# A change to a kernel

A Trainium2 kernel in raw Bass. Each change is traced through the code before it is run; then its result is given, and at the end why.

## The inputs

From the reference program:

~~~python
kernel_name = 'mk_macaron_d4_jaxref_r8_b2e1d4'
~~~

The reference program's inputs, by name, type and shape:

~~~text
L0_attn_hidden: float32 [8, 256, 128]
L0_attn_norm1_w: float32 [128]
L0_attn_norm2_w: float32 [128]
L0_attn_g_wq: float32 [128, 128]
L0_attn_g_kv_down: float32 [128, 32]
L0_attn_g_k_up: float32 [32, 32]
L0_attn_g_v_up: float32 [32, 32]
L0_attn_g_wo: float32 [128, 128]
L0_attn_l_wq: float32 [128, 128]
L0_attn_l_wk: float32 [128, 32]
L0_attn_l_wv: float32 [128, 32]
L0_attn_l_wo: float32 [128, 128]
L0_ffn_ln1_g: float32 [128]
L0_ffn_ln1_b: float32 [128]
L0_ffn_w1: float32 [512, 128]
L0_ffn_b1: float32 [512]
L0_ffn_ln2_g: float32 [512]
L0_ffn_ln2_b: float32 [512]
L0_ffn_w2: float32 [128, 512]
L0_ffn_b2: float32 [128]
L1_attn_W_in: float32 [384, 128]
L1_attn_W_out: float32 [128, 192]
L1_attn_A_log: float32 [192, 8]
L1_attn_B: float32 [192, 8]
L1_attn_C: float32 [192, 8]
L1_attn_ln_in_g: float32 [128]
L1_attn_ln_in_b: float32 [128]
L1_attn_ln_out_g: float32 [128]
L1_attn_ln_out_b: float32 [128]
L1_ffn_gate_w: float32 [8, 128]
L1_ffn_experts_gate_up: float32 [8, 352, 128]
L1_ffn_experts_down: float32 [8, 128, 176]
L1_ffn_shared_gate_w: float32 [352, 128]
L1_ffn_shared_up_w: float32 [352, 128]
L1_ffn_shared_down_w: float32 [128, 352]
L1_ffn_shared_expert_gate_w: float32 [1, 128]
L2_attn_w_qs: float32 [128, 1024]
L2_attn_w_ks: float32 [128, 1024]
L2_attn_w_vs: float32 [128, 1024]
L2_attn_w_rel_pos_k: float32 [192, 1024]
L2_attn_rel_embed_bias: float32 [1, 8, 1, 128]
L2_attn_rel_pos_bias: float32 [1, 8, 1, 128]
L2_attn_w_out: float32 [1024, 128]
L2_attn_b_out: float32 [128]
L2_ffn_Wg: float32 [128, 8]
L2_ffn_bg: float32 [8]
L2_ffn_W1: float32 [8, 128, 512]
L2_ffn_b1: float32 [8, 512]
L2_ffn_W2: float32 [8, 512, 128]
L2_ffn_b2: float32 [8, 128]
L3_attn_ln_g: float32 [128]
L3_attn_ln_b: float32 [128]
L3_attn_Wq: float32 [128, 128]
L3_attn_bq: float32 [128]
L3_attn_Wk: float32 [128, 128]
L3_attn_bk: float32 [128]
L3_attn_Wv: float32 [128, 128]
L3_attn_bv: float32 [128]
L3_ffn_w_shared_in: float32 [128, 256]
L3_ffn_w_shared_out: float32 [128, 128]
L3_ffn_w1_shared: float32 [128, 256]
L3_ffn_w2: float32 [8, 128, 128]
L3_ffn_w_gate: float32 [128, 8]
L3_ffn_gate_bias: float32 [8]
~~~

## The kernel

This version passes the check below. Parts that the changes do not touch are left out, as marked.

~~~python
import math
from contextlib import ExitStack
import numpy as np
import concourse.bass as bass
from concourse import mybir
F32 = mybir.dt.float32
F32R = mybir.dt.float32r
ALU = mybir.AluOpType
ACT = mybir.ActivationFunctionType
AX = mybir.AxisListType
P = 128
D = 128
NB = 8
SEQ = 256
PAIR = SEQ // P
NT = NB * PAIR
EPS = 1e-5
class Record:
    pass
def pipelined(eng, parts):
    first, last = min(ahead for ahead, part in parts), max(ahead for ahead, part in parts)
# ... lines 22 to 93 left out
def norm_power(nc, pool, m, nm, n):
    pool.wait_ge(nm.var_ready, n + 1)
    nc.gpsimd.tensor_tensor(nm.inv[:, :], nm.var[:, :], m.neg_half[:, 0:PAIR], ALU.pow).then_inc(nm.inv_ready, 1)
# ... lines 97 to 103 left out
def input_norm(nc, m):
    with ExitStack() as ctx:
# ... lines 106 to 118 left out
        def _(pool):
            pool.wait_ge(m.loaded["const"], m.total["const"])
            pipelined(pool, [(0, lambda u, n: norm_power(nc, pool, m, nms[u], n // 2))])
def ternary_weights(nc, m):
    with ExitStack() as ctx:
        sb = lambda name, shape: ctx.enter_context(nc.sbuf_tensor("tq_" + name, shape, F32))
        sem = lambda name: signal(nc, ctx, "tq_" + name)
# ... lines 126 to 128 left out
        part_ready, total_ready = sem("part_ready"), sem("total_ready")
# ... lines 130 to 164 left out
def ffn_ternary(nc, m, tag, issue_loads=None):
    HID, C = 512, 4
    with ExitStack() as ctx:
        sb = lambda name, shape: ctx.enter_context(nc.sbuf_tensor(f"{tag}_{name}", shape, F32))
        sem = lambda name: signal(nc, ctx, f"{tag}_{name}")
# ... lines 170 to 179 left out
        z_ready, xT_ready, hT_ready, h_ready = sem("z_ready"), sem("xT_ready"), sem("hT_ready"), sem("h_ready")
        hb_ready, g_ready, gn_ready = sem("hb_ready"), sem("g_ready"), sem("gn_ready")
        tr_ready, gT_ready, y_ready, y_used = sem("tr_ready"), sem("gT_ready"), sem("y_ready"), sem("y_used")
        block = ctx.enter_context(nc.Block())
        @block.tensor
        def _(pe):
            def turn_tokens(u, n):
                pe.wait_ge(z_ready, n + 1)
                for t in range(PAIR):
                    last = nc.tensor.transpose(ps_xT[:, t * P:(t + 1) * P], z[:, u, t, :], m.ident[:, :])
# ... lines 190 to 197 left out
            def turn_hidden(u, n):
                pe.wait_ge(gn_ready, n + 1)
                for t in range(PAIR):
                    for c in range(C):
                        last = nc.tensor.transpose(ps_g[:, t, c * P:(c + 1) * P], hid[:, u, t, c * P:(c + 1) * P],
                                                   m.ident[:, :])
                last.then_inc(tr_ready, 1)
            def result(u, n):
                pe.wait_ge(gT_ready, n + 1)
                pe.wait_ge(y_used, n + 1)
# ... lines 208 to 232 left out
        def _(dve):
            dve.sem_inc(y_used, 1)
# ... lines 235 to 247 left out
            def result_begin(u, n):
                dve.wait_ge(y_ready, n + 1)
                nc.vector.tensor_tensor(yb[:, :], ps_y, m.f0_b2[:, :], ALU.add).then_inc(y_used, 1)
# ... lines 251 to 257 left out
        def _(pool):
            power = lambda nm: lambda u, n: norm_power(nc, pool, m, nm, n)
# ... lines 260 to 264 left out
def route(nc, m, ctx, tag, w_gate, group, gate_bias=None, shared_gate=False, renormalise=False, bias2=None, split=False):
    E, E1 = 8, 9 if shared_gate else 8
    sb = lambda name, shape: ctx.enter_context(nc.sbuf_tensor(f"{tag}_{name}", shape, F32))
    sem = lambda name: signal(nc, ctx, f"{tag}_{name}")
# ... lines 269 to 276 left out
    tr_ready, xT_ready, lg_ready, sub_ready, exp_ready = (sem(k) for k in ("tr_ready", "xT_ready", "lg_ready", "sub_ready", "exp_ready"))
    gates_ready, gtr_ready, gT_ready, high_ready, low_ready = (
        sem(k) for k in ("gates_ready", "gtr_ready", "gT_ready", "high_ready", "low_ready"))
# ... lines 280 to 283 left out
    def tensor(pe):
        for q in range(4):
            for t in range(4):
                last = nc.tensor.transpose(m.psum[:, q, t * P:(t + 1) * P],
                                           m.XN[:, 2 * q + t // 2, (t % 2) * D:(t % 2 + 1) * D], m.ident[:, :])
# ... lines 289 to 298 left out
    def turn_gates(pe):
        pe.wait_ge(gates_ready, 1)
        nc.tensor.transpose(ps_gT, left[:, :, :].rearrange("p t e -> p (t e)"), m.ident[:, :]).then_inc(gtr_ready, 1)
        pe.wait_ge(gT_ready, 1)
    def scalar(act):
        nc.scalar.preload_act_table(ACT.Exp)
        for q in range(4):
            act.wait_ge(tr_ready, q + 1)
            nc.scalar.activation(XT[:, q * 512:(q + 1) * 512], m.psum[:, q, :], ACT.Copy).then_inc(xT_ready, 1)
            if split:
                nc.scalar.activation(m.XT_high[:, q * 512:(q + 1) * 512], m.psum[:, q, :], ACT.Copy).then_inc(high_ready, 1)
# ... lines 310 to 313 left out
    def vector(dve):
# ... lines 315 to 318 left out
        if split:
            for q in range(4):
                dve.wait_ge(high_ready, q + 1)
                part = slice(q * 512, (q + 1) * 512)
# ... lines 323 to 383 left out
def split_weights(nc, m, stack, group, raw):
    high, low = (stack.enter_context(nc.sbuf_tensor(f"{group}_{k}", raw.shape, F32R)) for k in ("high", "low"))
    with ExitStack() as ctx:
# ... lines 387 to 390 left out
        def _(act):
            act.wait_ge(m.loaded[group], m.total[group])
            for e in parts:
                nc.scalar.activation(high[:, e:e + 2, :], raw[:, e:e + 2, :], ACT.Copy).then_inc(high_ready, 1)
# ... lines 395 to 415 left out
def moe_gated(nc, m, tag, issue_loads=None):
    S, I2 = 10, 88
    with ExitStack() as ctx:
# ... lines 419 to 421 left out
        sem = lambda name: signal(nc, ctx, f"{tag}_{name}")
# ... lines 423 to 427 left out
        up_ready, silu_ready, hid_ready, y_ready, y_used = (sem(k) for k in ("up_ready", "silu_ready", "hid_ready", "y_ready", "y_used"))
# ... lines 429 to 432 left out
        def _(pe):
# ... lines 434 to 438 left out
            def step(n, e, last_step, has_prev):
# ... lines 440 to 444 left out
                pe.wait_ge(y_used, n * S + e + 1)
# ... lines 446 to 462 left out
        def _(dve):
            dve.sem_inc(y_used, 2)
            def add(n, e, last_step):
# ... lines 466 to 474 left out
                last.then_inc(y_used, 1)
# ... lines 476 to 498 left out
        def _(pool):
            with pool.Fori(0, NB) as n:
                norm_power(nc, pool, m, xn, n)
# ... lines 502 to 505 left out
def moe_gelu(nc, m, tag):
    S, C = 8, 4
    with ExitStack() as ctx:
# ... lines 509 to 512 left out
        sem = lambda name: signal(nc, ctx, f"{tag}_{name}")
# ... lines 514 to 517 left out
        up_ready, hid_ready, y_ready, y_used, bias_ready = (sem(k) for k in ("up_ready", "hid_ready", "y_ready", "y_used", "bias_ready"))
# ... lines 519 to 523 left out
        def _(pe):
# ... lines 525 to 529 left out
            def step(n, e, last_step, has_prev):
# ... lines 531 to 540 left out
                pe.wait_ge(y_used, n * S + e + 1)
# ... lines 542 to 561 left out
        def _(dve):
            dve.sem_inc(y_used, 2)
            def step(n, e, last_step, has_prev):
# ... lines 565 to 574 left out
                last.then_inc(y_used, 1)
# ... lines 576 to 585 left out
        def _(pool):
            with pool.Fori(0, NB) as n:
                norm_power(nc, pool, m, xn, n)
def moe_common(nc, m, tag):
    E = 8
    with ExitStack() as ctx:
        routing = route(nc, m, ctx, tag + "r", m.m3_gate[:, :], "m3", gate_bias=m.m3_gate_b[:, :])
        sb = lambda name, shape: ctx.enter_context(nc.sbuf_tensor(f"{tag}_{name}", shape, F32))
        sem = lambda name: signal(nc, ctx, f"{tag}_{name}")
# ... lines 595 to 600 left out
        up_ready, silu_ready, hid_ready, y_ready, shared_used, prod_ready, prod_used = (
            sem(k) for k in ("up_ready", "silu_ready", "hid_ready", "y_ready", "shared_used", "prod_ready", "prod_used"))
# ... lines 603 to 627 left out
        def _(act):
# ... lines 629 to 633 left out
            def gating(u, n):
                for t in range(PAIR):
                    act.wait_ge(y_ready, PAIR * n + t + 1)
                    act.wait_ge(prod_used, PAIR * n + t + 1)
                    for e in range(E):
                        last = nc.scalar.activation(prod[:, t, e, :], ps_y(t)[:, e * D:(e + 1) * D], ACT.Copy, scale=gates[:, u, t, e:e + 1])
# ... lines 640 to 666 left out
        def _(pool):
            with pool.Fori(0, NB) as n:
                norm_power(nc, pool, m, xn, n)
def state_space(nc, m, tag):
    I2, HALVES, S = 96, 2, 8
    GROUPS, PER = 6, 16
    CHUNK = 512
# ... lines 674 to 678 left out
    with ExitStack() as ctx:
        sb = lambda name, shape: ctx.enter_context(nc.sbuf_tensor(f"{tag}_{name}", shape, F32))
        sem = lambda name: signal(nc, ctx, f"{tag}_{name}")
        decay = sb("decay", [P, 2, HALVES * GROUPS])
        drive_w = sb("drive_w", [I2 + 2, HALVES, I2 * S])
        read_w = sb("read_w", [P, 2, HALVES, GROUPS, I2])
        shift = sb("shift", [I2, HALVES])
        rows_loaded, alog_loaded = sem("rows_loaded"), sem("alog_loaded")
        with ExitStack() as part:
            sbp = lambda name, shape: part.enter_context(nc.sbuf_tensor(f"{tag}p_{name}", shape, F32))
# ... lines 689 to 700 left out
            def _(pe):
                def turn(u, n):
                    pe.wait_ge(z_ready, n + 1)
                    for t in range(PAIR):
                        last = nc.tensor.transpose(ps_xT(u)[:, t * P:(t + 1) * P], z[:, u, t, :], m.ident[:, :])
# ... lines 706 to 735 left out
            def _(dve):
# ... lines 737 to 743 left out
                for c in range(HALVES):
                    nc.vector.tensor_tensor(drive_w[0:I2, c, :].rearrange("p (i s) -> p i s", s=S),
                                            m.ident[0:I2, 0:I2].unsqueeze(2).to_broadcast([I2, I2, S]),
# ... lines 747 to 773 left out
            def _(pool):
                with pool.Fori(0, NB) as n:
                    norm_power(nc, pool, m, zn, n)
        with ExitStack() as part:
            sbp = lambda name, shape: part.enter_context(nc.sbuf_tensor(f"{tag}s_{name}", shape, F32))
            semp = lambda name: signal(nc, part, f"{tag}s_{name}")
            RING = 3
            later = sbp("later", [P, CHUNK])
# ... lines 782 to 790 left out
            CHUNKS = HALVES * GROUPS * QUARTERS
            place = lambda k: (k // (GROUPS * QUARTERS), k // QUARTERS % GROUPS, k % QUARTERS)
            block = part.enter_context(nc.Block())
            @block.tensor
            def _(pe):
# ... lines 796 to 802 left out
                def read(k):
# ... lines 804 to 810 left out
                    last = nc.tensor.matmul(ps_y(q), read_w[:, 1, c, g, :], clamped[:, k % RING, :, 1],
                                            start=False, stop=(g == GROUPS - 1))
                    last.then_inc(states_used, 1)
                    if g == GROUPS - 1:
# ... lines 815 to 822 left out
            def _(act):
                act.wait_ge(later_ready, 1)
                def coefficients(j):
                    if j >= 2:
                        act.wait_ge(clamp_ready, QUARTERS * (j - 1))
                    nc.scalar.activation(linear_coef[:, j % 2, :], later[:, :], ACT.Copy, scale=decay[:, 0, j:j + 1])
                    nc.scalar.activation(clamp_coef[:, j % 2, :, 0], later[:, :], ACT.Copy, scale=decay[:, 1, j:j + 1]).then_inc(coef_ready, 1)
                def low(k):
                    act.wait_ge(linear_ready, k + 1)
                    nc.scalar.activation(bounds[:, k % RING, :, 0], bounds[:, k % RING, :, 1], ACT.Copy, scale=-1.0,
# ... lines 833 to 839 left out
                for k in range(CHUNKS + 3):
                    if k < CHUNKS:
                        low(k)
                    if k >= 3 and place(k - 3)[1] == GROUPS - 1:
                        move(k - 3)
                    if k % QUARTERS == QUARTERS - 1 and 1 < k // QUARTERS + 1 < HALVES * GROUPS:
                        coefficients(k // QUARTERS + 1)
            @block.vector
            def _(dve):
                nc.vector.memset(clamp_coef[:, :, :, 1], -1.0)
                nc.vector.memset(later[:, :], 1.0)
                nc.vector.drain()
                nc.vector.memset(later[:, :].rearrange("p (b t) -> p b t", t=SEQ)[:, :, 0:1], 0.0)
# ... lines 853 to 872 left out
            def _(pool):
                for c in range(HALVES):
                    nc.gpsimd.tensor_tensor(read_w[:, 0, c, :, :], m.a1_pick[:, :].rearrange("p (g i) -> p g i", g=GROUPS),
                                            m.a1_c_t[:, c * GROUPS:(c + 1) * GROUPS].unsqueeze(2).to_broadcast([P, GROUPS, I2]), ALU.mult)
# ... lines 877 to 879 left out
        with ExitStack() as part:
            sbp = lambda name, shape: part.enter_context(nc.sbuf_tensor(f"{tag}o_{name}", shape, F32))
# ... lines 882 to 924 left out
            def _(pool):
                with pool.Fori(0, NB) as n:
                    norm_power(nc, pool, m, on, n)
                    norm_power(nc, pool, m, xn, n)
# ... lines 929 to 946 left out
def grouped_attention(nc, m, tag, local):
    HEADS, KV, HD, GROUPS = 16, 4, 8, 8
    QK = HEADS + KV
    Q1 = 160 - P if local else P
    W0 = P + Q1
    W = W0 + P
    STRIP = 32
    w = m.a0l if local else m.a0g
    src = m.H1 if local else m.XN
    with ExitStack() as ctx:
        sb = lambda name, shape: ctx.enter_context(nc.sbuf_tensor(f"{tag}_{name}", shape, F32))
        sem = lambda name: signal(nc, ctx, f"{tag}_{name}")
# ... lines 959 to 966 left out
        kn = sb("kn", [P, PAIR, KV, HD])
        sbr = lambda name, shape: ctx.enter_context(nc.sbuf_tensor(f"{tag}_{name}", shape, F32R))
        qs, ks = sbr("qs", [P, PAIR, HEADS, 4 * HD]), sbr("ks", [P, PAIR, KV, 4 * HD])
        ident16, hidden = (ctx.enter_context(nc.sbuf_tensor(f"{tag}_{k}", [P, w], mybir.dt.bfloat16)) for k, w in (("ident16", P), ("hidden", W)))
        qT = sbr("qT", [P, 2, 4, SEQ])
        kT = sbr("kT", [P, 2, SEQ])
        va = sb("va", [P, 2, PAIR, KV, STRIP])
        pT = sb("pT", [P, 4, 2, W])
        ov = sb("ov", [P, 2, SEQ])
        rec = sb("rec", [P, PAIR, KV])
        o = sb("o", [P, PAIR, KV, 4, HD])
        oT = sb("oT", [P, SEQ])
# ... lines 979 to 985 stand in the diff
        ps_a, ps_b = m.psum[:, 4, 0:SEQ], m.psum[:, 5, 0:PAIR * 192].rearrange("p (t f) -> p t f", t=PAIR)
        ps_av = m.psum[:, 6, 0:SEQ]
        ps_back = m.psum[:, 7, 0:SEQ]
        ps_y = m.psum[:, 4, 0:SEQ]
        heads_of = lambda g: [(2 * (g % 2) + k, g // 2) for k in range(2)]
        block = ctx.enter_context(nc.Block())
# ... lines 992 to 997 stand in the diff
                last.then_inc(rT_ready, 1)
            def start_b(u, n):
                pe.wait_ge(xT_ready, n + 1)
# ... lines 1001 to 1029 stand in the diff
                for k, rows, j in heads:
                    nc.tensor.matmul(ps_s(g)[:, k, W0:W], kT[rows, u, P:SEQ], qT[rows, u, j, P:SEQ], start=False, stop=True, skip_group_check=True)
                for k in range(2):
                    if local:
                        last = nc.tensor.matmul(ps_s(g)[:, k, 0:W], ident16[:, :], hidden[:, 0:W], start=False, stop=True, skip_group_check=True)
                    else:
                        last = nc.tensor.matmul(ps_s(g)[:, k, 0:W].rearrange("p (b f) -> p b f", f=P)[:, 0:3:2, :], ident16[:, :],
                                                hidden[:, 0:P].unsqueeze(1).to_broadcast([P, 2, P]), start=False, stop=True, skip_group_check=True)
                last.then_inc(s_ready, 1)
            def values(u, n, j):
                pe.wait_ge(e_ready, GROUPS * n + 2 * j + 2)
                if not isinstance(n, int) or n or j > 0:
# ... lines 1042 to 1044 left out
                for kv in range(KV):
                    nc.tensor.matmul(strip(kv)[:, 0:W0], va[:, u, 0, kv, :], p(kv)[:, 0:W0], start=True, stop=True)
                for kv in range(KV):
                    last = nc.tensor.matmul(strip(kv)[:, P:SEQ], va[:, u, 1, kv, :], p(kv)[:, W0:W], start=False, stop=True, skip_group_check=True)
                last.then_inc(av_ready, 1)
            def turn_back(u, n, j):
                pe.wait_ge(av_moved, 4 * n + j + 1)
                if j or not isinstance(n, int) or n:
                    pe.wait_ge(o_ready, 4 * n + j)
                if j == 1 and (not isinstance(n, int) or n < NB - 1):
                    pe.wait_ge(kT_ready, n + 2)
                for t in range(PAIR):
                    last = nc.tensor.transpose(ps_back[:, t * P:(t + 1) * P], ov[:, j % 2, t * P:(t + 1) * P], m.ident[:, :])
                last.then_inc(back_ready, 1)
            def end_a(u, n):
                pe.wait_ge(o_ready, 4 * n + 4)
                for t in range(PAIR):
                    last = nc.tensor.transpose(ps_y[:, t * P:(t + 1) * P], o[:, t, :, :, :].rearrange("p k j f -> p (k j f)"), m.ident[:, :])
                last.then_inc(otr_ready, 1)
            def end_b(u, n):
                pe.wait_ge(oT_ready, n + 1)
                for t in range(PAIR):
# ... lines 1067 to 1073 stand in the diff
                start_a(0, 0)
# ... lines 1075 to 1080 stand in the diff
                for g in range(GROUPS):
                    if g < GROUPS - 1:
                        if prev or g:
                            pe.wait_ge(e_ready, GROUPS * n + g)
                        scores(u, n, g + 1)
                    if g == 0 and prev:
                        turn_back(1 - u, n - 1, 2)
                        values(1 - u, n - 1, 3)
                    if g == 2 and prev:
                        turn_back(1 - u, n - 1, 3)
                    if g in (4, 6):
# ... lines 1092 to 1105 stand in the diff
                        scores(1 - u, n + 1, 0)
            def tail(u, n):
                turn_back(u, n, 2)
                values(u, n, 3)
                turn_back(u, n, 3)
                end_a(u, n)
                end_b(u, n)
            threaded_two_ahead(pe, first, unit, tail)
        @block.scalar
        def _(act):
            nc.scalar.preload_act_table_set("natural_log_exp_and_others")
            def start_b(u, n):
                act.wait_ge(rT_ready, n + 1)
                nc.scalar.activation(xT[:, :], ps_a, ACT.Identity, scale=w.norm[:, 0:1]).then_inc(xT_ready, 1)
            def start_c(u, n):
                if not local:
                    act.wait_ge(lat_ready, n + 1)
                    nc.scalar.activation(lat[:, :], ps_a[0:32, :], ACT.Copy).then_inc(latT_ready, 1)
            def start_d(u, n):
                act.wait_ge(ss_ready, n + 1)
# ... lines 1126 to 1136 stand in the diff
            def move_values(u, n, j):
                act.wait_ge(av_ready, 4 * n + j + 1)
                nc.scalar.activation(ov[:, j % 2, :], ps_av, ACT.Copy).then_inc(av_moved, 1)
            def end_b(u, n):
                act.wait_ge(otr_ready, n + 1)
                nc.scalar.activation(oT[:, :], ps_y, ACT.Copy).then_inc(oT_ready, 1)
            def first():
                act.wait_ge(m.loaded["a0"], m.total["a0"])
# ... lines 1145 to 1168 stand in the diff
            threaded_two_ahead(act, first, unit, tail)
        @block.vector
        def _(dve):
            def start_a(u, n):
                norm_begin(nc, rn, lambda t: tile_of(src, n, t), eps=1e-6, rms=True)
            def start_b(u, n):
                norm_end(nc, dve, rn, n, lambda t: tile_of(src, n, t), lambda t: r[:, t, :], rms=True).then_inc(r_ready, 1)
            def start_d(u, n):
                dve.wait_ge(p_ready, n + 1)
                even = ps_b[:, :, 0:QK * HD].rearrange("p t (h i two) -> p t h i two", h=QK, two=2)
                out = rot[:, :, :].rearrange("p t (h i two) -> p t h i two", h=QK, two=2)
                table = lambda v: v.unsqueeze(2).to_broadcast([P, PAIR, QK, HD // 2])
                nc.vector.tensor_copy(va[:, u, :, :, 0:HD], ps_b[:, :, QK * HD:192].rearrange("p t (g f) -> p t g f", g=KV))
                for half, (a, b, op) in enumerate(((w.cos, w.sin, ALU.subtract), (w.sin, w.cos, ALU.add))):
                    nc.vector.tensor_tensor(tmp[:, 0, :, :, :], even[:, :, :, :, 0], table(a[:, :, :]), ALU.mult)
                    nc.vector.tensor_tensor(tmp[:, 1, :, :, :], even[:, :, :, :, 1], table(b[:, :, :]), ALU.mult)
                    nc.vector.drain()
                    nc.vector.tensor_tensor(out[:, :, :, :, half], tmp[:, 0, :, :, :], tmp[:, 1, :, :, :], op)
                    nc.vector.drain()
                sq = tmp[:, :, :, :, :].rearrange("p a t h i -> p (a t h i)")
                flat = rot[:, :, :].rearrange("p t f -> p (t f)")
                nc.vector.tensor_tensor(sq, flat, flat, ALU.mult)
                nc.vector.drain()
                nc.vector.tensor_reduce(ss[:, :], sq.rearrange("p (h f) -> p h f", f=HD), AX.X, ALU.add)
                nc.vector.drain()
                nc.vector.tensor_scalar(ss[:, :], ss[:, :], 1.0 / HD, 1e-6, ALU.mult, ALU.add).then_inc(ss_ready, 1)
            def start_d2(u, n):
                dve.wait_ge(ssinv_ready, n + 1)
                scale = inv[:, :].rearrange("p (t h) -> p t h", t=PAIR)
                for t in range(PAIR):
                    nc.vector.tensor_tensor(qn[:, t, :, :], rot[:, t, 0:P].rearrange("p (h f) -> p h f", f=HD),
                                            scale[:, t, 0:HEADS].unsqueeze(2).to_broadcast([P, HEADS, HD]), ALU.mult)
                    nc.vector.tensor_tensor(kn[:, t, :, :], rot[:, t, P:P + KV * HD].rearrange("p (h f) -> p h f", f=HD),
                                            scale[:, t, HEADS:QK].unsqueeze(2).to_broadcast([P, KV, HD]), ALU.mult)
# ... lines 1203 to 1205 left out
                nc.vector.tensor_copy(slots(qs[:, :, :, :])[:, :, 0:3:2, :], whole(qn[:, :, :, :]).unsqueeze(2).to_broadcast([P, PAIR * HEADS, 2, HD]))
                nc.vector.tensor_copy(slots(ks[:, :, :, :])[:, :, 0:2, :], whole(kn[:, :, :, :]).unsqueeze(2).to_broadcast([P, PAIR * KV, 2, HD]))
                nc.vector.drain()
                nc.vector.tensor_tensor(slots(qs[:, :, :, :])[:, :, 1, :], whole(qn[:, :, :, :]), slots(qs[:, :, :, :])[:, :, 0, :].bitcast(F32), ALU.subtract)
                nc.vector.tensor_tensor(slots(ks[:, :, :, :])[:, :, 2, :], whole(kn[:, :, :, :]), slots(ks[:, :, :, :])[:, :, 0, :].bitcast(F32),
                                        ALU.subtract).then_inc(qk_ready, 1)
            def start_e(u, n):
                dve.wait_ge(qkT_ready, n + 1)
                nc.vector.tensor_copy(kT[:, u, :], ps_back).then_inc(kT_ready, 1)
            def normalise(u, n, j):
                dve.wait_ge(back_ready, 4 * n + j + 1)
                back = ps_back.rearrange("p (t k f) -> p t k f", t=PAIR, f=STRIP)
                nc.vector.reciprocal(rec[:, :, :], back[:, :, :, HD])
                nc.vector.drain()
                nc.vector.tensor_tensor(o[:, :, :, j, :], back[:, :, :, 0:HD], rec[:, :, :].unsqueeze(3).to_broadcast([P, PAIR, KV, HD]),
                                        ALU.mult).then_inc(o_ready, 1)
            def end_c(u, n):
                dve.wait_ge(y_ready, n + 1)
                nc.vector.tensor_tensor(r2[:, :], ps_y, pair_of(src, n), ALU.add).then_inc(y_used, 1)
                nc.vector.drain()
                if local:
# ... lines 1227 to 1230 left out
            def first():
                dve.wait_ge(m.loaded["a0"], m.total["a0"])
                nc.vector.memset(va[:, :, :, :, :], 1.0)
                nc.vector.memset(qs[:, :, :, 3 * HD:4 * HD].bitcast(F32), 0.0)
                nc.vector.memset(ks[:, :, :, 3 * HD:4 * HD].bitcast(F32), 0.0)
                nc.vector.drain()
                nc.vector.tensor_copy(ident16[:, :], m.ident[:, :])
                nc.vector.tensor_scalar(hidden[:, 0:W if local else P], (m.window_mask if local else m.causal_mask)[:, :], 1.0, 30000.0, ALU.subtract, ALU.mult)
                start_a(0, 0)
                start_b(0, 0)
                start_d(0, 0)
                start_d2(0, 0)
                start_a(1, 1)
                start_b(1, 1)
# ... lines 1245 to 1270 stand in the diff
                end_c(u, n)
                if local:
                    residual_end(nc, dve, m, xn, n)
            threaded_two_ahead(dve, first, unit, tail)
        @block.gpsimd
        def _(pool):
            def first():
# ... lines 1278 to 1287 stand in the diff
            threaded_two_ahead(pool, first, unit, tail)
def latent_and_local_attention(nc, m):
    grouped_attention(nc, m, "global", False)
    grouped_attention(nc, m, "local", True)
def full_attention(nc, m, tag):
    HEADS, HD, GROUPS, STRIP = 16, 8, 8, 32
    with ExitStack() as ctx:
        sb = lambda name, shape: ctx.enter_context(nc.sbuf_tensor(f"{tag}_{name}", shape, F32))
        sbr = lambda name, shape: ctx.enter_context(nc.sbuf_tensor(f"{tag}_{name}", shape, F32R))
        sem = lambda name: signal(nc, ctx, f"{tag}_{name}")
        z = sb("z", [P, PAIR, D])
# ... lines 1299 to 1309 left out
        z_ready, zT_ready, xT_ready, qk_ready, st_ready, turned, moved, v_ready, va_ready = (
            sem(k) for k in ("z_ready", "zT_ready", "xT_ready", "qk_ready", "st_ready", "turned", "moved", "v_ready", "va_ready"))
        plain_ready, nmax_ready, shift_ready, shift_turned, shift_moved = (
            sem(k) for k in ("plain_ready", "nmax_ready", "shift_ready", "shift_turned", "shift_moved"))
        s_ready, e_ready, av_ready, av_moved, back_ready, o_ready = (
            sem(k) for k in ("s_ready", "e_ready", "av_ready", "av_moved", "back_ready", "o_ready"))
# ... lines 1316 to 1325 left out
        def _(pe):
            def start_a(u, n):
                if not isinstance(n, int) or n:
                    pe.wait_ge(shift_moved, 2 * n)
                pe.wait_ge(z_ready, n + 1)
                for t in range(PAIR):
                    last = nc.tensor.transpose(ps_x[:, 0, t * P:(t + 1) * P], z[:, t, :], m.ident[:, :])
                last.then_inc(zT_ready, 1)
            def start_b(u, n):
                pe.wait_ge(xT_ready, n + 1)
                for t in range(PAIR):
                    last = nc.tensor.matmul(ps_x[:, t, :], xT[:, t * P:(t + 1) * P], m.a3_qk[:, :], start=True, stop=True)
                last.then_inc(qk_ready, 1)
            def turn_heads(out, a, half):
                for j in range(2):
                    for t in range(PAIR):
                        heads = slice(8 * half + 4 * j, 8 * half + 4 * j + 4)
                        last = nc.tensor.transpose(out[:, j, t * P:(t + 1) * P], st[:, t, a, heads, :].rearrange("p h f -> p (h f)").bitcast(F32),
                                                   m.ident[:, :])
# ... lines 1345 to 1355 left out
            def plain_scores(u, n, h):
# ... lines 1357 to 1362 left out
                rows, j = slice(STRIP * (h % 4), STRIP * (h % 4 + 1)), h // 4
# ... lines 1364 to 1366 left out
            def turn_shifted(u, n, half):
                pe.wait_ge(shift_ready, 2 * n + half + 1)
                turn_heads(ps_x, 0, half).then_inc(shift_turned, 1)
            def scores(u, n, g):
                if g in (0, 4):
                    pe.wait_ge(shift_moved, 2 * n + g // 4 + 1)
                if g > 1:
                    pe.wait_ge(e_ready, GROUPS * n + g - 1)
                elif not isinstance(n, int) or n:
                    pe.wait_ge(e_ready, GROUPS * n + g - 1)
                for t in range(PAIR):
                    for k, (rg, j) in enumerate(heads_of(g)):
                        rows = slice(STRIP * rg, STRIP * (rg + 1))
                        last = nc.tensor.matmul(ps_s(g)[:, 2 * k + t, :], kT[rows, u, j, t * P:(t + 1) * P], q_shifted[rows, j, :], start=True, stop=True)
                last.then_inc(s_ready, 1)
            def values(u, n, j):
                pe.wait_ge(e_ready, GROUPS * n + 2 * j + 2)
                if j or not isinstance(n, int) or n:
# ... lines 1385 to 1390 left out
            def turn_back(u, n, j):
                pe.wait_ge(av_moved, 4 * n + j + 1)
                for t in range(PAIR):
                    last = nc.tensor.transpose(ps_back[:, t * P:(t + 1) * P], ov[:, j % 2, t * P:(t + 1) * P], m.ident[:, :])
# ... lines 1395 to 1404 left out
            def unit(u, n, prev, next):
                for g in range(GROUPS):
                    if g == 1:
                        turn_shifted(u, n, 1)
                    if g < GROUPS - 1:
                        scores(u, n, g + 1)
                    if g == 0 and prev:
                        values(1 - u, n - 1, 3)
                    if g == 1 and prev:
                        turn_back(1 - u, n - 1, 3)
                    if g == 1 and next:
                        start_a(1 - u, n + 1)
                    if g == 2 and next:
# ... lines 1418 to 1420 left out
                    if g == 7 and next:
# ... lines 1422 to 1424 left out
                    if g == 3 and next:
                        turn_stack(1 - u, n + 1)
                    if g > 3 and next:
                        for h in range(4 * g - 16, 4 * g - 12):
                            plain_scores(1 - u, n + 1, h)
                    if g == 7 and next:
# ... lines 1431 to 1436 left out
        def _(act):
            nc.scalar.preload_act_table(ACT.Exp)
            def start_b(u, n):
                act.wait_ge(zT_ready, n + 1)
                nc.scalar.activation(xT[:, :], ps_x[:, 0, :], ACT.Identity, bias=m.a3_ln_b[:, 0:1], scale=m.a3_ln_g[:, 0:1]).then_inc(xT_ready, 1)
            def move_stack(u, n):
                for r in range(4):
                    act.wait_ge(turned, 4 * n + r + 1)
                    to = q_plain[:, :, :] if r > 1 else kT[:, u, :, :]
                    nc.scalar.activation(to[:, 2 * (r % 2):2 * (r % 2) + 2, :], ps_stack(r), ACT.Copy).then_inc(moved, 1)
            def move_shifted(u, n, half):
                act.wait_ge(shift_turned, 2 * n + half + 1)
                nc.scalar.activation(q_shifted[:, 2 * half:2 * half + 2, :], ps_x, ACT.Copy).then_inc(shift_moved, 1)
            def exps(n, g):
                act.wait_ge(s_ready, GROUPS * n + g + 1)
                nc.scalar.activation(pT[:, g % 4, :, :], ps_s(g), ACT.Exp).then_inc(e_ready, 1)
            def move_values(u, n, j):
                act.wait_ge(av_ready, 4 * n + j + 1)
                nc.scalar.activation(ov[:, j % 2, :], ps_av, ACT.Copy).then_inc(av_moved, 1)
# ... lines 1456 to 1460 left out
            def unit(u, n, prev, next):
                for g in range(GROUPS):
# ... lines 1463 to 1465 left out
                    if g == 0 and prev:
# ... lines 1467 to 1469 left out
                    if g == 1 and next:
                        start_b(1 - u, n + 1)
                    if g == 3 and next:
                        move_stack(1 - u, n + 1)
                    if g == 7 and next:
# ... lines 1475 to 1477 left out
        def _(dve):
            def start_a(u, n):
                norm_begin(nc, zn, lambda t: tile_of(m.XN, n, t))
            def start_b(u, n):
                norm_end(nc, dve, zn, n, lambda t: tile_of(m.XN, n, t), lambda t: z[:, t, :]).then_inc(z_ready, 1)
            def start_c(u, n):
                dve.wait_ge(qk_ready, n + 1)
                nc.vector.tensor_tensor(qk[:, :, :], ps_x, m.a3_bqk[:, :].unsqueeze(1).to_broadcast([P, PAIR, 2 * D]), ALU.add)
                nc.vector.memset(st[:, :, 0, :, 3 * HD:3 * HD + 2].bitcast(F32), 0.0)
                nc.vector.drain()
                part = lambda a: qk[:, :, a * D:(a + 1) * D].rearrange("p t (h f) -> p t h f", f=HD)
                slot = lambda a, k: st[:, :, a, :, k * HD:(k + 1) * HD]
                nc.vector.tensor_copy(st[:, :, :, :, 0:HD].rearrange("p t a h f -> p (t a h) f"), qk[:, :, :].rearrange("p t (h f) -> p (t h) f", f=HD))
                nc.vector.tensor_copy(slot(0, 2), part(0))
                nc.vector.tensor_copy(slot(1, 1), part(1))
                nc.vector.drain()
                nc.vector.tensor_tensor(slot(0, 1), part(0), slot(0, 0).bitcast(F32), ALU.subtract)
                nc.vector.tensor_tensor(slot(1, 2), part(1), slot(1, 0).bitcast(F32), ALU.subtract).then_inc(st_ready, 1)
            def start_d(u, n):
                dve.wait_ge(v_ready, n + 1)
                nc.vector.tensor_tensor(va[:, u, :, :, 0:HD], ps_v.rearrange("p (t h f) -> p t h f", t=PAIR, h=HEADS),
                                        m.a3_bv[:, :].rearrange("p (h f) -> p h f", h=HEADS).unsqueeze(1).to_broadcast([P, PAIR, HEADS, HD]),
                                        ALU.add).then_inc(va_ready, 1)
# ... lines 1501 to 1503 left out
            def shift(u, n, half):
                nc.vector.drain()
                heads = slice(8 * half, 8 * half + 8)
                low = nmax[:, heads, :].rearrange("p h t -> p t h")
                nc.vector.tensor_copy(st[:, :, 0, heads, 3 * HD], low)
                nc.vector.drain()
                nc.vector.tensor_tensor(st[:, :, 0, heads, 3 * HD + 1], low, st[:, :, 0, heads, 3 * HD].bitcast(F32), ALU.subtract).then_inc(shift_ready, 1)
            def normalise(u, n, j):
                dve.wait_ge(back_ready, 4 * n + j + 1)
                back = ps_back.rearrange("p (t k f) -> p t k f", t=PAIR, f=STRIP)
                nc.vector.reciprocal(rec[:, :, :], back[:, :, :, HD])
                nc.vector.drain()
                nc.vector.tensor_tensor(o[:, :, :, j, :], back[:, :, :, 0:HD], rec[:, :, :].unsqueeze(3).to_broadcast([P, PAIR, 4, HD]),
                                        ALU.mult).then_inc(o_ready, 1)
# ... lines 1518 to 1539 left out
            def unit(u, n, prev, next):
                for g in range(GROUPS):
                    if g == 0:
                        shift(u, n, 1)
                    if g == 0 and next:
                        start_a(1 - u, n + 1)
                    if g == 1 and next:
                        start_b(1 - u, n + 1)
                    if g == 1 and prev:
                        normalise(1 - u, n - 1, 3)
                        end_a(1 - u, n - 1)
                    if g == 2 and prev:
                        end_b(1 - u, n - 1)
                    if g == 3 and next:
                        start_c(1 - u, n + 1)
                    if g == 3:
                        normalise(u, n, 0)
                    if g == 3 and next:
                        start_d(1 - u, n + 1)
                    if g > 3 and next:
                        for h in range(4 * g - 16, 4 * g - 12):
                            maxima(1 - u, n + 1, h)
                    if g == 5 and next:
                        shift(1 - u, n + 1, 0)
                    if g in (5, 7):
                        normalise(u, n, g // 2 - 1)
            def tail(u, n):
                normalise(u, n, 3)
# ... lines 1568 to 1571 left out
        def _(pool):
            def first():
                norm_power(nc, pool, m, zn, 0)
            def unit(u, n, prev, next):
                if next:
                    norm_power(nc, pool, m, zn, n + 1)
                if prev:
                    norm_power(nc, pool, m, xn, n - 1)
            threaded(pool, first, unit, lambda u, n: norm_power(nc, pool, m, xn, n))
def relative_attention(nc, m, tag):
# ... lines 1582 to 1585 left out
    with ExitStack() as ctx:
        sb = lambda name, shape: ctx.enter_context(nc.sbuf_tensor(f"{tag}r_{name}", shape, F32))
        sem = lambda name: signal(nc, ctx, f"{tag}r_{name}")
        w_rel, positions = sb("w_rel", [96, 2, 1024]), sb("positions", [96, 2, 512])
        loaded, tr_ready, rel_ready, rel_moved = (sem(k) for k in ("loaded", "tr_ready", "rel_ready", "rel_moved"))
# ... lines 1591 to 1596 left out
        def _(pe):
            for q in range(4):
                for t in range(4):
                    last = nc.tensor.transpose(m.psum[:, q, t * P:(t + 1) * P],
                                               m.XN[:, 2 * q + t // 2, (t % 2) * D:(t % 2 + 1) * D], m.ident[:, :])
# ... lines 1602 to 1611 left out
        def _(act):
            nc.scalar.preload_act_table(ACT.Exp)
            for h in range(H):
                act.wait_ge(rel_ready, h + 1)
                nc.scalar.activation(rel_k[:, h, :], m.psum[:, 4 + h % 4, :], ACT.Copy).then_inc(rel_moved, 1)
# ... lines 1617 to 1621 left out
    with ExitStack() as ctx:
        sb = lambda name, shape: ctx.enter_context(nc.sbuf_tensor(f"{tag}_{name}", shape, F32))
        sem = lambda name: signal(nc, ctx, f"{tag}_{name}")
# ... lines 1625 to 1636 left out
        names = ("xs_ready", "qk_ready", "q_ready", "v_ready", "v_moved", "pos_ready", "pos_moved", "s_ready", "s_used",
                 "nmax_ready", "e_ready", "p_ready", "tr_ready", "pT_ready", "oT_ready", "o_moved", "y_ready", "y_used")
        (xs_ready, qk_ready, q_ready, v_ready, v_moved, pos_ready, pos_moved, s_ready, s_used,
         nmax_ready, e_ready, p_ready, tr_ready, pT_ready, oT_ready, o_moved, y_ready, y_used) = (sem(k) for k in names)
        pos_written = [sem(f"pos_written{j}") for j in range(2)]
        pos_shifted = [sem(f"pos_shifted{j}") for j in range(S4)]
# ... lines 1643 to 1650 left out
        def run(eng, parts):
# ... lines 1652 to 1659 left out
            def batch(u, n, prev, next):
                for k in range(H):
                    slot(u, n, k, (-1,) * prev + (0,) + (1,) * next)
# ... lines 1663 to 1667 left out
        def _(pe):
# ... lines 1669 to 1680 left out
            def transposes(u, n, h):
                pe.wait_ge(p_ready, H * n + h + 1)
                for kt in range(2):
                    for t in range(PAIR):
                        last = nc.tensor.transpose(ps_t[:, kt, t * P:(t + 1) * P], p[:, h % 2, t, kt * P:(kt + 1) * P], m.ident[:, :])
                last.then_inc(tr_ready, 1)
            def projections(u, n, h):
# ... lines 1688 to 1691 left out
                last.then_inc(qk_ready, 1)
# ... lines 1693 to 1703 left out
            def share(u, n, h):
                pe.wait_ge(o_moved, H * n + h + 2)
                pe.wait_ge(y_used, H * n + h + 1)
# ... lines 1707 to 1712 left out
        def _(act):
# ... lines 1714 to 1720 left out
            def positions(u, n, h):
                act.wait_ge(pos_ready, H * n + h + 1)
                act.wait_ge(pos_written[h % 2], 16 * (H // 2 * n + h // 2) + 16)
                nc.scalar.activation(pos[:, h % 2, :, :], ps_pos, ACT.Copy).then_inc(pos_moved, 1)
            def projections(u, n, h):
                act.wait_ge(qk_ready, H * n + h + 1)
                nc.scalar.activation(q1[:, h % S4, :], ps_qk[:, 0, :], ACT.Identity, bias=m.a2_embed_bias[:, h:h + 1], scale=SCALE)
                nc.scalar.activation(q2[:, :], ps_qk[:, 0, :], ACT.Identity, bias=m.a2_pos_bias[:, h:h + 1], scale=SCALE)
                nc.scalar.activation(kk[:, h % S4, :], ps_qk[:, 1, :], ACT.Copy).then_inc(q_ready, 1)
            def values(u, n, h):
                act.wait_ge(oT_ready, H * n + h + 1)
                nc.scalar.activation(oT[:, h % 2, :], ps_o, ACT.Copy).then_inc(o_moved, 1)
            run(act, [(0, exponentials), (3, positions), (4, projections), (-1, values)])
        @block.vector
        def _(dve):
# ... lines 1736 to 1754 left out
            def share(u, n, h):
# ... lines 1756 to 1758 left out
                nc.vector.tensor_tensor(acc[:, :], ps_y, before, ALU.add).then_inc(y_used, 1)
# ... lines 1760 to 1769 left out
            dve.sem_inc(y_used, 1)
# ... lines 1771 to 1774 left out
        def _(pool):
# ... lines 1776 to 1778 left out
            def end(u, n, h):
                if h == H - 1:
                    norm_power(nc, pool, m, xn, n)
# ... lines 1782 to 1793 left out
def build(nc, h, out):
    with ExitStack() as ctx:
# ... lines 1796 to 1798 left out
        m.psum = ctx.enter_context(nc.psum_tensor("psum", [P, 8, 512], F32))
# ... lines 1800 to 1809 left out
        m.ident = weight("const", "ident", [P, P])
# ... lines 1811 to 1962 left out
def kernel(**a):
# ... lines 1964 to 1967 left out
    arrays = {
        "x": c(a["L0_attn_hidden"].reshape(NB * SEQ, D)),
        "ident": np.eye(P, dtype=np.float32),
# ... lines 1971 to 2042 left out
~~~

## The check

Each version is built for the chip and then run in the instruction-level simulator with its race detector on. The run must end, and the outputs must be finite and agree with the reference within bounds. A version can fail by a data race, a semaphore race, a deadlock, NaN or inf, wrong values, a read of memory that it has not written, or a refusal by the build. The simulator fills memory that was never written with NaN and refuses most reads of bytes that still belong to an earlier tile.

## Change 1, to the kernel above

~~~diff
--- before.py
+++ after.py
@@ -979,7 +979,8 @@
         r2 = sb("r2", [P, PAIR * D])
         rn, xn = make_norm(nc, ctx, f"{tag}_rn"), make_norm(nc, ctx, f"{tag}_xn")
         r_ready, rT_ready, xT_ready, lat_ready, latT_ready, p_ready = (sem(k) for k in ("r_ready", "rT_ready", "xT_ready", "lat_ready", "latT_ready", "p_ready"))
-        ss_ready, ssinv_ready, qk_ready, qkT_ready, qT_ready, kT_ready = (sem(k) for k in ("ss_ready", "ssinv_ready", "qk_ready", "qkT_ready", "qT_ready", "kT_ready"))
+        ss_ready, ssinv_ready, qk_ready, qsT_ready, qkT_ready, qT_ready, kT_ready = (
+            sem(k) for k in ("ss_ready", "ssinv_ready", "qk_ready", "qsT_ready", "qkT_ready", "qT_ready", "kT_ready"))
         s_ready, e_ready, av_ready, av_moved, back_ready, o_ready, otr_ready, oT_ready, y_ready, y_used = (
             sem(k) for k in ("s_ready", "e_ready", "av_ready", "av_moved", "back_ready", "o_ready", "otr_ready", "oT_ready", "y_ready", "y_used"))
         ps_s = lambda g: m.psum[:, 2 * (g % 2):2 * (g % 2) + 2, :]
@@ -992,6 +993,8 @@
         @block.tensor
         def _(pe):
             def start_a(u, n):
+                if not isinstance(n, int) or n > 1:
+                    pe.wait_ge(y_used, n - 1)
                 pe.wait_ge(r_ready, n + 1)
                 for t in range(PAIR):
                     last = nc.tensor.transpose(ps_a[:, t * P:(t + 1) * P], r[:, t, :], m.ident[:, :])
@@ -1001,29 +1004,41 @@
                 if not local:
                     nc.tensor.matmul(ps_a[0:32, :], w.down[:, :], xT[:, :], start=True, stop=True).then_inc(lat_ready, 1)
                 else:
+                    pass
+            def start_c(u, n):
+                if not isinstance(n, int) or n:
+                    pe.wait_ge(qT_ready, 2 * n)
+                if local:
                     for t in range(PAIR):
                         last = nc.tensor.matmul(ps_b[:, t, :], xT[:, t * P:(t + 1) * P], w.qkv[:, :], start=True, stop=True)
                     last.then_inc(p_ready, 1)
-            def start_c(u, n):
-                if not local:
+                else:
                     pe.wait_ge(latT_ready, n + 1)
                     for t in range(PAIR):
                         nc.tensor.matmul(ps_b[:, t, 0:P], xT[:, t * P:(t + 1) * P], w.q[:, :], start=True, stop=True)
                         last = nc.tensor.matmul(ps_b[:, t, P:192], lat[:, t * P:(t + 1) * P], w.kv[:, :], start=True, stop=True)
                     last.then_inc(p_ready, 1)
+            def turn_queries(u, n, half):
+                for j in range(2):
+                    for t in range(PAIR):
+                        heads = slice(KV * (2 * half + j), KV * (2 * half + j + 1))
+                        last = nc.tensor.transpose(m.psum[:, 5, j * SEQ + t * P:j * SEQ + (t + 1) * P],
+                                                   qs[:, t, heads, :].rearrange("p h f -> p (h f)").bitcast(F32), m.ident[:, :])
+                last.then_inc(qsT_ready, 1)
             def start_d(u, n):
                 pe.wait_ge(qk_ready, n + 1)
+                turn_queries(u, n, 0)
                 if not isinstance(n, int) or n:
                     pe.wait_ge(o_ready, 4 * n - 3)
-                if not isinstance(n, int) or n > 1:
-                    pe.wait_ge(y_used, n - 1)
-                for t in range(PAIR):
-                    for j in range(4):
-                        nc.tensor.transpose(m.psum[:, 4 + j // 2, (j % 2) * SEQ + t * P:(j % 2) * SEQ + (t + 1) * P],
-                                            qs[:, t, KV * j:KV * (j + 1), :].rearrange("p h f -> p (h f)").bitcast(F32), m.ident[:, :])
+                for t in range(PAIR):
                     last = nc.tensor.transpose(ps_back[:, t * P:(t + 1) * P], ks[:, t, :, :].rearrange("p h f -> p (h f)").bitcast(F32), m.ident[:, :])
                 last.then_inc(qkT_ready, 1)
+            def start_e(u, n):
+                pe.wait_ge(qT_ready, 2 * n + 1)
+                turn_queries(u, n, 1)
             def scores(u, n, g):
+                if g == GROUPS // 2:
+                    pe.wait_ge(qT_ready, 2 * n + 2)
                 heads = [(k, slice(4 * HD * kv, 4 * HD * (kv + 1)), j) for k, (kv, j) in enumerate(heads_of(g))]
                 for k, rows, j in heads:
                     nc.tensor.matmul(ps_s(g)[:, k, 0:W0], kT[rows, u, 0:P], qT[rows, u, j, 0:W0], start=True, stop=True)
@@ -1067,7 +1082,7 @@
                     last = nc.tensor.matmul(ps_y[:, t * D:(t + 1) * D], oT[:, t * P:(t + 1) * P], w.o[:, :], start=True, stop=True)
                 last.then_inc(y_ready, 1)
             def ready(n):
-                pe.wait_ge(qT_ready, n + 1)
+                pe.wait_ge(qT_ready, 2 * n + 1)
                 pe.wait_ge(kT_ready, n + 1)
             def first():
                 pe.wait_ge(m.loaded["a0"], m.total["a0"])
@@ -1075,6 +1090,9 @@
                 start_b(0, 0)
                 start_c(0, 0)
                 start_d(0, 0)
+                start_e(0, 0)
+                start_a(1, 1)
+                start_b(1, 1)
                 ready(0)
                 scores(0, 0, 0)
             def unit(u, n, prev, next, later):
@@ -1092,14 +1110,20 @@
                         turn_back(u, n, g // 2 - 2)
                     if g in (2, 4, 6):
                         values(u, n, g // 2 - 1)
-                    if g < 3 and next:
-                        (start_a, start_b, start_c)[g](1 - u, n + 1)
+                    if g == 0 and next:
+                        start_c(1 - u, n + 1)
                     if g == 3 and prev:
                         end_a(1 - u, n - 1)
                     if g == 4 and prev:
                         end_b(1 - u, n - 1)
                     if g == 5 and next:
                         start_d(1 - u, n + 1)
+                    if g == 6 and next:
+                        start_e(1 - u, n + 1)
+                    if g == 6 and later:
+                        start_a(u, n + 2)
+                    if g == 7 and later:
+                        start_b(u, n + 2)
                     if g == 7 and next:
                         pe.wait_ge(e_ready, GROUPS * n + g)
                         ready(n + 1)
@@ -1126,11 +1150,9 @@
                 nc.scalar.activation(inv[:, :], ss[:, :], ACT.Ln)
                 nc.scalar.drain()
                 nc.scalar.activation(inv[:, :], inv[:, :], ACT.Exp, scale=-0.5).then_inc(ssinv_ready, 1)
-            def start_e(u, n):
-                act.wait_ge(qkT_ready, n + 1)
-                for k in range(2):
-                    last = nc.scalar.activation(qT[:, u, 2 * k:2 * k + 2, :].rearrange("p j f -> p (j f)"), m.psum[:, 4 + k, :], ACT.Copy)
-                last.then_inc(qT_ready, 1)
+            def start_e(u, n, half):
+                act.wait_ge(qsT_ready, 2 * n + half + 1)
+                nc.scalar.activation(qT[:, u, 2 * half:2 * half + 2, :].rearrange("p j f -> p (j f)"), m.psum[:, 5, :], ACT.Copy).then_inc(qT_ready, 1)
             def exps(u, n, g):
                 act.wait_ge(s_ready, GROUPS * n + g + 1)
                 nc.scalar.activation(pT[:, g % 4, :, :], ps_s(g)[:, :, 0:W], ACT.Exp, scale=float(HD) ** -0.5).then_inc(e_ready, 1)
@@ -1145,24 +1167,27 @@
                 start_b(0, 0)
                 start_c(0, 0)
                 start_d(0, 0)
-                start_e(0, 0)
+                start_e(0, 0, 0)
+                start_e(0, 0, 1)
+                start_b(1, 1)
+                start_c(1, 1)
             def unit(u, n, prev, next, later):
                 for g in range(GROUPS):
                     exps(u, n, g)
-                    if g == 0 and next:
-                        start_b(1 - u, n + 1)
                     if g == 1 and prev:
                         move_values(1 - u, n - 1, 3)
-                    if g == 1 and next:
-                        start_c(1 - u, n + 1)
                     if g in (3, 5, 7):
                         move_values(u, n, g // 2 - 1)
+                    if g == 3 and next:
+                        start_d(1 - u, n + 1)
                     if g == 4 and prev:
                         end_b(1 - u, n - 1)
-                    if g == 4 and next:
-                        start_d(1 - u, n + 1)
-                    if g == 6 and next:
-                        start_e(1 - u, n + 1)
+                    if g in (5, 6) and next:
+                        start_e(1 - u, n + 1, g - 5)
+                    if g == 6 and later:
+                        start_b(u, n + 2)
+                    if g == 7 and later:
+                        start_c(u, n + 2)
             def tail(u, n):
                 move_values(u, n, 3)
                 end_b(u, n)
@@ -1245,26 +1270,28 @@
                 start_e(0, 0)
             def unit(u, n, prev, next, later):
                 for g in range(GROUPS):
-                    if g in (0, 2) and prev:
-                        normalise(1 - u, n - 1, 2 + g // 2)
+                    if g == 0 and prev:
+                        normalise(1 - u, n - 1, 2)
+                    if g == 1 and next:
+                        start_d(1 - u, n + 1)
+                    if g == 2 and prev:
+                        normalise(1 - u, n - 1, 3)
+                    if g == 2 and later:
+                        start_a(u, n + 2)
                     if g == 3 and next:
-                        start_d(1 - u, n + 1)
-                    if g == 4 and next:
                         start_d2(1 - u, n + 1)
                     if g == 4:
                         normalise(u, n, 0)
-                    if g == 5 and prev:
+                    if g == 4 and later:
+                        start_b(u, n + 2)
+                    if g == 4 and prev:
                         end_c(1 - u, n - 1)
                     if g == 5 and next:
                         start_e(1 - u, n + 1)
                     if g == 6 and prev and local:
                         residual_end(nc, dve, m, xn, n - 1)
-                    if g == 6 and later:
-                        start_a(u, n + 2)
                     if g == 6:
                         normalise(u, n, 1)
-                    if g == 7 and later:
-                        start_b(u, n + 2)
             def tail(u, n):
                 normalise(u, n, 2)
                 normalise(u, n, 3)
@@ -1278,10 +1305,10 @@
                 norm_power(nc, pool, m, rn, 0)
                 norm_power(nc, pool, m, rn, 1)
             def unit(u, n, prev, next, later):
+                if later:
+                    norm_power(nc, pool, m, rn, n + 2)
                 if prev and local:
                     norm_power(nc, pool, m, xn, n - 1)
-                if later:
-                    norm_power(nc, pool, m, rn, n + 2)
             def tail(u, n):
                 if local:
                     norm_power(nc, pool, m, xn, n)
~~~

### Trace

1. The hunks in the diff's order.
- 979: adds semaphore `qsT_ready`.
- 992: `start_a` gains a wait `y_used >= n - 1`; it writes `ps_a` (bank 4).
- 1001: projections into `ps_b` (bank 5) move wholly into `start_c`, behind `qT_ready >= 2*n`. Query transposes go through bank 5 in two halves. `start_d` keeps the key transposes (bank 7) and loses its `y_used` wait. `start_e` turns half 1. `scores` waits `qT_ready >= 2*n + 2` at g = 4.
- 1067: `ready` waits `2*n + 1`.
- 1075: the PE prologue adds `start_e(0, 0)`, `start_a(1, 1)`, `start_b(1, 1)`.
- 1092: PE unit has `start_c(n+1)` at g 0, `start_e(n+1)` at g 6, `start_a(n+2)` at g 6, `start_b(n+2)` at g 7.
- 1126, 1145: ScalarE `start_e` takes a half and reads bank 5; its prologue and unit are reordered.
- 1245: VectorE unit is reordered (`start_d` g 1, `start_d2` g 3, `start_a(n+2)` g 2, `start_b(n+2)` g 4, `end_c` g 4).
- 1278: the Pool order of the two `norm_power` calls is swapped.

2. Halves of the query turn, prologue. PE `turn_queries(0, 0, 0)` follows `qk_ready >= 1` and posts `qsT_ready` = 1. ScalarE `start_e(0, 0, 0)` waits `2*0 + 0 + 1` = 1, copies `m.psum[:, 5, :]` (2 x 256 = 512 fp32, exactly one bank) into `qT[:, 0, 0:2]` and posts `qT_ready` = 1. PE `start_e(0, 0)` waits 1, overwrites bank 5 and posts 2. ScalarE then waits 2 and posts `qT_ready` = 2. Scores for g 0 to 3 use `j = g // 2` = 0 or 1, which is half 0; g 4 starts j = 2 and waits 2. The counts agree. A transpose whose source is bitcast to F32 writes fp32 into fp32 PSUM, as did the replaced lines.

3. Does `ps_b` get overwritten while bank 5 is still being read? `start_c(1)` in unit 0 waits `qT_ready >= 2`, after both ScalarE copies. VectorE reads of `ps_b` in `start_d` precede `qk_ready` on VectorE, with `drain` calls and later operations between them, and `turn_queries(.., 0)` waits for `qk_ready`. Closed by `pe.wait_ge(qk_ready, n + 1)`.

4. Prologue use of bank 4, `xT` and `lat`. PE `start_a(1, 1)` rewrites `ps_a`. ScalarE's read of it in `start_b(0)` ended before `xT_ready` = 1, and its read in `start_c(0)` ended before `latT_ready` = 1, which PE waited on in its own `start_c(0, 0)`. ScalarE `start_b(1, 1)` overwrites `xT` only after `rT_ready >= 2`, posted after PE's `start_c(0)` matmuls; the Trainium skill's TensorE page states that matmuls start and complete in program order. `lat` is rewritten only after `lat_ready >= 2`, later in that same order. No fault here.

5. `qs` and `r` reuse. VectorE `start_d2(1)` rewrites `qs` after `ssinv_ready >= 2`, which descends from `p_ready >= 2`. PE posts that in `start_c(1)`, behind its `start_e(0, 0)`, so the transposes of `qs` for n = 0 are done. `start_b(2)` at VectorE g 4 rewrites `r` after the same `p_ready >= 2`, behind PE's `start_a(1, 1)`. Both close on `p_ready`.

6. Unit 0 of the global call, walked on PE.
- g 0: `start_c(1)` passes with `qT_ready` = 2 and `latT_ready` = 2, the latter from ScalarE's prologue.
- g 4: `turn_back(0, 0)` posts `back_ready` = 1; VectorE `normalise(0, 0)` posts `o_ready` = 1.
- g 5: `start_d(1)` waits `qk_ready >= 2` (VectorE `start_d2(1)` at g 3, after ScalarE's `start_d` at its own g 3) and `o_ready >= 4 - 3` = 1. Both arrive.
- g 6: `turn_back(0, 1)` waits `kT_ready >= 2`, which VectorE `start_e(1)` posts at g 5 after `qkT_ready` = 2. Then `values(0, 2)`. Then `start_e(1)` waits `qT_ready >= 3`, which ScalarE posts at g 5.
- g 6 continues with `if g == 6 and later: start_a(u, n + 2)`, that is `start_a(0, 2)`.

7. Who can satisfy that call's first wait? The new lines are `if not isinstance(n, int) or n > 1: pe.wait_ge(y_used, n - 1)`. With n = 2 the wait is `y_used >= 1`; a symbolic n gives the same value. The increment is in `end_c`: `nc.vector.tensor_tensor(r2[:, :], ps_y, pair_of(src, n), ALU.add).then_inc(y_used, 1)`, once per n, so a count of 1 needs `end_c(0)`.

`end_c(1 - u, n - 1)` is called under `if g == 4 and prev`, so `end_c(0)` belongs to VectorE's unit 1. It begins with `dve.wait_ge(y_ready, n + 1)`, here `y_ready >= 1`. `y_ready` comes from PE `end_b(0)`, called under `if g == 4 and prev`, hence in PE's unit 1. PE is still at g 6 of unit 0, and its waits are in program order. PE therefore waits on work that stands later in its own stream.

8. Can an initial credit break the cycle? Other functions open with `dve.sem_inc(y_used, 1)` or 2. Here the vector block goes straight from `def _(dve):` to `def start_a`, and its `first()` is printed down to `start_e(0, 0)` with no `sem_inc`. The scalar and Pool bodies contain none either. Lines 1227 to 1230, inside `end_c` or just after it, are left out, but they cannot run earlier than `end_c`, whose own first wait is the blocked one. `signal` and `threaded_two_ahead` are left out too; the calls fix the meaning of `n + 2`, and a `later` that holds in unit 0 is what lets batches 2 to 7 receive any `start_a` at all.

9. The passing code's constant agrees with this reading. The old `start_d(n)` held `y_used >= n - 1` and ran in unit n - 1, so unit 1's `start_d(2)` needed count 1, produced by `end_c(0)` in that same unit. PE's `end_b(0)` at g 4 came before it at g 5. `start_a(n)` now runs one unit earlier, in unit n - 2, where only `end_c(n - 3)` has completed and the count is n - 2. The wait was moved unchanged and asks for one more than is reachable there. With n = 2 the reachable count is 0.

10. State at the stop. VectorE finishes unit 0 (`normalise(0, 1)` has `back_ready` = 2) and waits in unit 1 at g 0 for `back_ready >= 3`, which needs PE unit 1. ScalarE finishes its early g 6 work and waits in `start_b(0, 2)` for `rT_ready >= 3`, from the blocked `start_a`. Pool, after `norm_power(rn, 2)`, has nothing that feeds `y_used`. No engine can advance.

11. Remaining places. ScalarE `start_b(n+2)` and `start_c(n+2)` pair with PE g 6 and g 7. The Pool swap matches VectorE's new order, with `start_a(n+2)` at g 2 before the residual norm at g 6. The race checks in steps 3 to 5 closed for everything reached before the stop.

12. Weighing: the only fault found is the `y_used >= 1` wait in the first unit of the global attention. It is met on every schedule. The forecast is a hang, with PE blocked in `start_a(0, 2)`.

Verdict before the run: it deadlocks (chance of passing: 3 in 100).

### Result

The version deadlocked.

~~~text
DeadlockException: Deadlock detected!
simulate(): machine quiescent with 11 timeline(s) still parked — deadlock:
  Core 0: DVE waits for PE, PE waits for DVE.
  The program has branches, so an instruction said to be still to come may never run.
  Core 0: DVE is stuck at I-2437 (Reciprocal, kernel.py:1243): global_back_ready (Sem157) is 2 and must be >= 3. PE I-1193 (Matmult, kernel.py:1072) would add 1, but comes 23 instructions after I-1152, where PE is stuck; 21 more instructions would add to it.
  Core 0: PE is stuck at I-1152 (EventSemaphore, just before kernel.py:1000): global_y_used (Sem162) is 0 and must be >= 1. DVE I-2515 (TensorTensor, kernel.py:1249) would add 1, but comes 55 instructions after I-2437, where DVE is stuck; 5 more instructions would add to it.
  Core 0: PL is stuck at I-2812 (TensorTensor, kernel.py:96): global_rn_var_ready (Sem136) is 3 and must be >= 4. DVE I-2487 (TensorScalarPtr, kernel.py:82)
~~~

## Trying a fix

Step 7 found it. `global_y_used` is 0 and PE wants 1 in `start_a(0, 2)`; the DVE adder in `end_c(0)` lies beyond `global_back_ready` >= 3, which parked PE must supply. Step 9 gives the miscount: `start_a(n)` moved to unit n - 2, so its wait must be `n - 2`.

~~~diff
--- before.py
+++ after.py
@@ -994,6 +994,6 @@
         def _(pe):
             def start_a(u, n):
-                if not isinstance(n, int) or n > 1:
-                    pe.wait_ge(y_used, n - 1)
+                if not isinstance(n, int) or n > 2:
+                    pe.wait_ge(y_used, n - 2)
                 pe.wait_ge(r_ready, n + 1)
                 for t in range(PAIR):
~~~

In unit n, `start_a(u, n + 2)` now asks `y_used >= n`, supplied by `end_c(n - 1)` at g 4, whose `y_ready` PE posts at its own g 4. That is also the last read of bank 4 before the overwrite. In the last units `o_ready`, posted after the preceding `end_c`, guards `end_a`. The hang stopped the run in unit 0, so a later race on reordered buffers, or in left-out lines, could still show; the printed orders close. Chance of passing: 88 in 100.

The patched version passed the check.

The run confirms that unit 0 no longer blocks and that both attention calls end with correct values; the patched version was not run on a chip. The patch cures the fault, adds no order and gives up nothing of the change. The forecast's "stopped the run in unit 0" holds for PE and, by the code, for ScalarE, which waits in `start_b(0, 2)` for the blocked `start_a`; VectorE and Pool had reached unit 1. No run tested the `n > 2` guard apart from the new count, and no other printed wait needs mending.

## Why change 1 failed

A wait may ask only for increments that can come before it without later work of the waiting engine. That follows from each engine's in-order stream. Before the change the same count stood in `start_d`, one unit later and behind PE's `end_b(n - 2)`, which protected it. A chip would be harmed as well: the Trainium skill's page on hangs lists an unsatisfiable set of semaphore waits as a cause (not run).

The trace in hindsight. Steps 7 and 9 decided it and hold: the first finds the increment behind PE's own unit 1, the second gives the arithmetic that the patched version uses. Step 10 placed VectorE correctly; ScalarE's predicted stop is not among the printed lines. Step 8 rested on `signal` and `threaded_two_ahead`, which are left out; the result bears out both readings, with no initial credit and `later` true in unit 0. The trace named no second fault, and the patched version's pass showed none.

To carry over. When a pipelined stage moves earlier together with its semaphore wait, recount the threshold at the new place: list which increments can come before it without needing later instructions of the waiting engine itself.
